# A change to a kernel

A Trainium2 kernel in raw Bass. Each change is traced through the code before it is run; then its result is given, and at the end why.

## The inputs

From the reference program:

~~~python
kernel_name = 'mk_vit_tower_d1_tok_img1024_r4_e381e9'
~~~

The reference program's inputs, by name, type and shape:

~~~text
x: float32 [64, 3, 96, 96]
L0_tok_W: float32 [256, 768]
L0_tok_b: float32 [256]
L0_tok_cls_token: float32 [1, 1, 256]
L0_tok_pos_embedding: float32 [1, 37, 256]
L0_attn_Wq: float32 [256, 1024]
L0_attn_bq: float32 [1024]
L0_attn_Wk: float32 [256, 1024]
L0_attn_bk: float32 [1024]
L0_attn_Wv: float32 [256, 1024]
L0_attn_bv: float32 [1024]
L0_attn_Wo: float32 [1024, 256]
L0_attn_bo: float32 [256]
L0_ffn_q_node_w: float32 [15, 256]
L0_ffn_q_node_b: float32 [15]
L0_ffn_q_w1: float32 [16, 256, 64]
L0_ffn_q_b1: float32 [16, 64]
L0_ffn_q_w2: float32 [16, 64, 256]
L0_ffn_q_b2: float32 [16, 256]
L0_ffn_k_node_w: float32 [15, 256]
L0_ffn_k_node_b: float32 [15]
L0_ffn_k_w1: float32 [16, 256, 64]
L0_ffn_k_b1: float32 [16, 64]
L0_ffn_k_w2: float32 [16, 64, 256]
L0_ffn_k_b2: float32 [16, 256]
L0_ffn_v_node_w: float32 [15, 256]
L0_ffn_v_node_b: float32 [15]
L0_ffn_v_w1: float32 [16, 256, 64]
L0_ffn_v_b1: float32 [16, 64]
L0_ffn_v_w2: float32 [16, 64, 256]
L0_ffn_v_b2: float32 [16, 256]
~~~

## The kernel

This version passes the check below. Parts that the changes do not touch are left out, as marked.

~~~python
import concourse.bass as bass
from concourse import mybir
from contextlib import ExitStack
import numpy as np
IMAGES, CHANNELS, SIDE, PATCH, D = 64, 3, 96, 16, 256
PATCHES = (SIDE // PATCH) ** 2
PER_TILE = 3
ROWS = PER_TILE * (PATCHES + 1) + 1
TILES = -(-IMAGES // PER_TILE)
GT = 4
GROUPS = -(-TILES // GT)
TAIL = TILES - GT * (GROUPS - 1)
W = GT * ROWS
KX = CHANNELS * PATCH * PATCH // 128
KD = D // 128
HEADS, HD = 16, 64
PAIRS = HEADS // 2
# ... lines 18 to 27 left out
WT = 2 * GT * KX * ROWS
WQ = WT + 2 * KX * D
WSIZE = 2 * KD * INNER
WK, WV, WO = WQ + WSIZE, WQ + 2 * WSIZE, WQ + 3 * WSIZE
ARENA = WO + WSIZE
W1 = [0, WQ, WV]
W2 = [WSIZE, WK, WO]
STAGE = 1024
NODE_W = -1
PIECES, _at = [], 0
_HALVES = [(w, WSIZE // 2, half * STAGE, STAGE) for half in range(2) for w in (WV, WQ, WK, WO)]
_TREES = [(w, WSIZE // 2, half * STAGE, STAGE) for t in range(TREES) for w in (W1[t], W2[t]) for half in range(2)]
for _dst, _size, _off, _n in [(WT, KX * D, 0, STAGE), (WT, KX * D, STAGE, KX * D - STAGE), *_HALVES,
                              (NODE_W, KD * 128, 0, KD * 128), *_TREES]:
    PIECES.append((_at, _n, _dst, _size, _off))
    _at += _n
WT_PIECES = 2
HALF_PIECES = 4
P1_PIECES = WT_PIECES + 2 * HALF_PIECES + 1
SLOTS = 4
EARLY = P1_PIECES + 4
CONSTS = 4
CONSTS2 = 5
def first_group(g):
    return isinstance(g, int) and g == 0
def build_program(nc, x, weights, pos, tok, ident, mask, mask_bias, bv, bo, cols, e_mask, b1, b2, steer, out):
    f32, f32r, bf16 = mybir.dt.float32, mybir.dt.float32r, mybir.dt.bfloat16
    ALU, ACT, AX = mybir.AluOpType, mybir.ActivationFunctionType, mybir.AxisListType
    R = ROWS
    HW = GT * R // 2
    with ExitStack() as ctx:
        def sb(name, shape, dt=f32):
            return ctx.enter_context(nc.sbuf_tensor("sb_" + name, shape, dt))
        def sem(name):
            return ctx.enter_context(nc.semaphore(name))
        arena = sb("arena", [128, ARENA], f32r)
        node_w = sb("node_w", [128, 2, KD, 128], f32r)
        xT = sb("xT", [128, 2, KD, W], f32r)
        pairT = sb("pairT", [128, 3, 2, W], f32r)
        e_sb = sb("e_sb", [128, TREES, HID], bf16)
        b2_sb = sb("b2_sb", [128, TREES, D], f32r)
        routeT = sb("routeT", [128, W], bf16)
        selT = sb("selT", [128, W], f32r)
        bitsT = sb("bitsT", [128, W], bf16)
        steer_sb = sb("steer_sb", [128, 256], bf16)
        x_raw = sb("x_raw", [128, GT, KX * R])
        x_flat = x_raw[:, :, :].rearrange("p t n -> p (t n)")
        h_all = sb("h_all", [128, TILES, D])
        xn = sb("xn", [R, GT, D])
        q_pad = sb("q_pad", [128, 2, 2, GT, 2, R], f32r)
        k_high = sb("k_high", [128, 2, W], f32r)
        v_sb = sb("v_sb", [128, 2, GT, D])
        s_sb = sb("s_sb", [128, 2, GT, 2 * R])
        bv_sb = sb("bv_sb", [R, INNER])
        bo_sb = sb("bo_sb", [R, D])
        pos_sb = sb("pos_sb", [R, D])
        mask_sb = sb("mask_sb", [R, R])
        maskb_sb = sb("maskb_sb", [R, R])
        id_sb = sb("id_sb", [128, 128])
# ... lines 87 to 93 stand in the diff
        var2 = sb("var2", [R, TILES])
        std2 = sb("std2", [R, TILES])
        rstd2 = sb("rstd2", [R, TILES])
        neg_max = sb("neg_max", [R, GT])
        row_sum = sb("row_sum", [R, GT])
        row_inv = sb("row_inv", [R, GT])
        h_stage = h_all[:, 3 * GT:5 * GT, :].rearrange("p t n -> p (t n)")
        k_low = pairT[:, 2, :, :]
        first_stage = h_all[:, GT:5 * GT, :].rearrange("p t n -> p (t n)")
        v_stage = v_sb[:, :, :, :].rearrange("p a t n -> p a (t n)")
        s_stage = s_sb[:, :, :, :].rearrange("p a t n -> p (a t n)")
        qT = x_flat[:, 0:2 * KD * W].rearrange("p (z k w) -> p z k w", z=2, k=KD)
        soft_in = s_sb[0:R, 0, 0:2, :].rearrange("p a b -> p (a b)")
        probs = s_sb[0:R, 0, 2:4, :].rearrange("p a b -> p (a b)")
        probsT = s_sb[0:R, 1, 0:2, :].rearrange("p a b -> p (a b)")
        v2 = v_sb[0:R, 0, :, :]
        out_sb = v_sb[0:R, 1, :, :]
        banks = [ctx.enter_context(nc.psum_tensor(f"bank{i}", [128, 512], f32)) for i in range(8)]
        ring = banks[0:2]
        wo_acc = banks[2:4]
        s_ps = banks[4:6]
# ... lines 115 to 126 left out
        staged = [sem(f"staged{i}") for i in range(SLOTS)]
# ... lines 128 to 132 left out
        x_lo = sem("x_lo")
        tok_done = sem("tok_done")
        h_ready = sem("h_ready")
        stat_step = sem("stat_step")
# ... lines 137 to 145 left out
        v_ready = sem("v_ready")
        q_done = sem("q_done")
# ... lines 148 to 150 left out
        k_done = sem("k_done")
        k_ready = sem("k_ready")
# ... lines 153 to 158 left out
        h2_ready = sem("h2_ready")
# ... lines 160 to 181 left out
        def part(base, size, low):
            return arena[:, base + low * size:base + (low + 1) * size]
        def tok_w(k, low):
            return part(WT, KX * D, low)[:, k * D:(k + 1) * D]
        def in_w(base, k, c, n, low):
            at = c // 512 * STAGE + k * 512 + c % 512
            return part(base, KD * INNER, low)[:, at:at + n]
        def out_w(base, c, m, n, low):
            return part(base, CH * D, low)[:, c * D + m:c * D + m + n]
# ... lines 191 to 195 left out
        def slot(i):
            n = PIECES[i][1]
            if i < P1_PIECES:
                at, arrived, turn = i % SLOTS, staged, i // SLOTS + 1
                dst = first_stage[:, at * STAGE:at * STAGE + n]
            elif i < EARLY:
                at, arrived, turn = (i - P1_PIECES) % 2, staged2, (i - P1_PIECES) // 2 + 1
                dst = x_flat[:, at * STAGE:at * STAGE + n]
            else:
                at, arrived, turn = (i - EARLY) % 2, staged3, (i - EARLY) // 2 + 1
                dst = (v_stage[:, 1, 0:n], s_stage[:, 0:n])[at]
            return dst, arrived[at], 16 * turn
        PRODUCTS = [(0, 0), (0, 1), (1, 0)]
        def tiles_of(g, lo, n):
            return bass.ds(g * GT + lo, n)
        def embed_bank(nt, tp):
            return ring[tp if nt == GT else 1]
# ... lines 213 to 220 stand in the diff
            return (i,) if first_group(g) and j <= 5 else ()
        def for_groups(eng, body):
            body(0, GT, GT)
            with eng.Fori(1, GROUPS - 2) as g:
                body(g, GT, GT)
            body(GROUPS - 2, GT, TAIL)
            body(GROUPS - 1, TAIL, 0)
        block = ctx.enter_context(nc.Block())
        @block.sync
        def _(sp):
            def load_x(g, half):
                sp.dma_start(x_raw[:, 2 * half:2 * half + 2, :],
                             x[tiles_of(g, 2 * half, 2), :, :].rearrange("t p n -> p t n")).then_inc(x_loaded[half], 16)
            def load_piece(i):
                at, n, _, _, _ = PIECES[i]
                dst, arrived, _ = slot(i)
                if SLOTS <= i < P1_PIECES:
                    sp.wait_ge(piece_lo, i + 1 - SLOTS)
                if P1_PIECES + 2 <= i < EARLY or i >= EARLY + 2:
                    sp.wait_ge(piece_lo, i - 1)
                sp.dma_start(dst, weights[:, at:at + n]).then_inc(arrived, 16)
            load_piece(0)
            load_x(0, 0)
            load_piece(1)
            load_x(0, 1)
            for i in range(WT_PIECES, SLOTS):
                load_piece(i)
# ... lines 248 to 258 stand in the diff
            sp.wait_ge(x_lo, 2 * (GROUPS - 1))
            load_x(GROUPS - 1, 0)
            sp.wait_ge(x_lo, 2 * (GROUPS - 1) + 1)
            for i in range(P1_PIECES, EARLY):
                load_piece(i)
            sp.wait_ge(o_done, PAIRS * (2 * (GROUPS - 1) + TAIL // 2))
            for i in range(EARLY, len(PIECES)):
                load_piece(i)
            def store(g, nt):
                sp.wait_ge(out_ready, 2 * g + nt // 2)
                sp.dma_start(out[tiles_of(g, 0, nt), :, :].rearrange("t p n -> p t n"),
                             out_sb[:, 0:nt, :]).then_inc(stored, 16)
            with sp.Fori(0, GROUPS - 1) as g:
                store(g, GT)
            store(GROUPS - 1, TAIL)
            sp.wait_ge(stored, 16 * GROUPS)
        @block.gpsimd
        def _(pool):
            nc.gpsimd.memset(q_pad[:, :, :, :, :, :].bitcast(f32), 0.0).then_inc(prelude, 1)
            def split_biases():
                b1_raw = h_stage[0:TREES, 0:HID]
                b2_raw = h_stage[:, STAGE:STAGE + TREES * D]
# ... lines 281 to 305 left out
            def add_bo(g, nt):
                pool.wait_ge(xn_ready, g + 1)
                h = h_all[0:R, tiles_of(g, 0, nt), :]
                nc.gpsimd.tensor_tensor(h, h, bo_sb[:, :].unsqueeze(1).to_broadcast([R, nt, D]), ALU.add).then_inc(bo_added, 1)
            def x_split_lo(g, half):
                pool.wait_ge(x_hi, 2 * g + half + 1)
                n = 2 * KX * R
                nc.gpsimd.tensor_tensor(arena[:, XLO + half * n:XLO + (half + 1) * n],
                                        x_raw[:, 2 * half:2 * half + 2, :].rearrange("p t n -> p (t n)"),
                                        arena[:, XHI + half * n:XHI + (half + 1) * n].bitcast(f32),
                                        ALU.subtract).then_inc(x_lo, 1)
# ... lines 317 to 321 left out
            with pool.Fori(2, GROUPS - 1) as g:
# ... lines 323 to 337 left out
            def normalise(g, nt):
                pool.wait_ge(rstd2_ready, g + 1)
                pool.wait_ge(t_done, KD * (GROUPS + g))
                cut = tiles_of(g, 0, nt)
                nc.gpsimd.tensor_tensor(xn[:, 0:nt, :], h_all[0:R, cut, :], mean2[:, cut].unsqueeze(2).to_broadcast([R, nt, D]),
                                        ALU.subtract).then_inc(centred, 1)
                pool.wait_ge(centred, g + 1)
                nc.gpsimd.tensor_tensor(xn[:, 0:nt, :], xn[:, 0:nt, :], rstd2[:, cut].unsqueeze(2).to_broadcast([R, nt, D]),
# ... lines 346 to 349 left out
            pool.wait_ge(tok_done, 2 * (GROUPS - 1) + TAIL // 2)
# ... lines 351 to 354 left out
            with pool.Fori(1, GROUPS - 1) as g:
# ... lines 356 to 358 left out
        def _(act):
# ... lines 360 to 363 left out
            def x_split_hi(g, half):
                act.wait_ge(x_loaded[half], 16 * (g + 1))
                if not first_group(g):
                    act.wait_ge(tok_done, 2 * g)
# ... lines 368 to 371 left out
            def root(g, nt):
                act.wait_ge(var_ready, g + 1)
                nc.scalar.activation(std[:, 0:nt], mv[:, 0:nt, 1], ACT.Sqrt).then_inc(std_ready, 1)
            def transposed_hi(n, nt):
                for k in range(KD):
                    act.wait_ge(t_done, KD * n + k + 1)
                    nc.scalar.activation(xT[:, 0, k, 0:nt * R], ring[k][:, 0:nt * R], ACT.Copy).then_inc(xT_hi, 1)
            def q_evac_hi(g, nt, j):
                act.wait_ge(q_done, PAIRS * g + j + 1)
# ... lines 381 to 388 left out
            def k_evac_hi(g, nt, j):
                act.wait_ge(k_done, PAIRS * g + j + 1)
# ... lines 391 to 397 left out
                    for half in range(2):
                        rows = slice(HD * half, HD * (half + 1))
                        src = o_ps[tp][rows, 0:2 * HW].rearrange("p (t h r) -> p t h r", t=2, h=2)
                        last = nc.scalar.activation(
                            pairT[rows, j % 2, 0, tp * HW:(tp + 1) * HW].rearrange("p (t r) -> p t r", r=R),
                            src[:, :, half, :], ACT.Copy)
                    last.then_inc(o_hi, 1)
            for i in (0, 1):
                split_hi(i)
                x_split_hi(0, i)
            for i in range(2, 6):
                split_hi(i)
            root(0, GT)
            transposed_hi(0, GT)
# ... lines 412 to 418 stand in the diff
                    for i in late_pieces(g, j):
# ... lines 420 to 436 stand in the diff
                nc.scalar.activation(std2[:, tiles_of(g, 0, nt)], var2[:, tiles_of(g, 0, nt)], ACT.Sqrt).then_inc(std2_ready, 1)
            for_groups(act, attention)
            root2(GROUPS - 1, TAIL)
            def hidden_hi(g, nt, s):
                act.wait_ge(up_done, 3 * CH * g + s + 1)
                if s >= 3:
                    act.wait_ge(down_done, 3 * CH * g + s - 2)
                nc.scalar.activation(pairT[:, s % 3, 0, 0:nt * R], hid_ps[s % 3][:, 0:nt * R], ACT.Relu).then_inc(hid_hi, 1)
            def probs_out(g, nt):
                act.wait_ge(pt_done, g + 1)
                nc.scalar.activation(probsT[:, 0:nt * R], ring[1][0:R, 0:nt * R], ACT.Copy).then_inc(pt_ready, 1)
            def ffn(g, nt, nxt, first=False):
                for s in range(TREES * CH + 2):
                    if s < TREES * CH:
                        hidden_hi(g, nt, s)
                    if first and s % 2 == 0 and EARLY + s // 2 < len(PIECES):
                        if s == 0:
                            act.wait_ge(piece_lo, EARLY)
                            act.wait_ge(q_done, PAIRS * GROUPS)
                            act.wait_ge(k_done, PAIRS * GROUPS)
# ... lines 457 to 477 left out
            with act.Fori(1, GROUPS - 2) as g:
                ffn(g, GT, GT)
            ffn(GROUPS - 2, GT, TAIL)
            ffn(GROUPS - 1, TAIL, 0)
            exps(GROUPS - 1, TAIL)
            probs_out(GROUPS - 1, TAIL)
        @block.vector
        def _(dve):
            def split_lo(i):
                src, _, _ = slot(i)
                dve.wait_ge(piece_hi, i + 1)
                nc.vector.tensor_tensor(piece_dst(i, 1), src, piece_dst(i, 0).bitcast(f32),
                                        ALU.subtract).then_inc(piece_lo, 1)
            def x_split_lo(g, half):
                dve.wait_ge(x_hi, 2 * g + half + 1)
                n = 2 * KX * R
                nc.vector.tensor_tensor(arena[:, XLO + half * n:XLO + (half + 1) * n],
# ... lines 495 to 524 stand in the diff
                    last = nc.vector.tensor_scalar(xn[:, t, :], h_all[0:R, tiles_of(g, t, 1), :].rearrange("p t n -> p (t n)"),
                                                   mv[:, t, 0:1], rstd[:, t:t + 1], ALU.subtract, ALU.mult)
                last.then_inc(xn_ready, 1)
            def transposed_lo(n, nt):
                for k in range(KD):
                    dve.wait_ge(xT_hi, KD * n + k + 1)
                    nc.vector.tensor_tensor(xT[:, 1, k, 0:nt * R], ring[k][:, 0:nt * R],
                                            xT[:, 0, k, 0:nt * R].bitcast(f32), ALU.subtract).then_inc(xT_lo, 1)
            def v_evac(g, nt, quarter, tp):
                if quarter >= 2:
                    dve.wait_ge(o_done, 2 * PAIRS * g + nt // 2 * (2 * quarter - 2))
                dve.wait_ge(v_done, PAIRS * g + nt // 2 * quarter + tp + 1)
                nc.vector.tensor_tensor(v_sb[0:R, quarter % 2, 2 * tp:2 * tp + 2, :],
                                        v_bank(nt, quarter, tp)[0:R, :].rearrange("p (t n) -> p t n", t=2),
                                        bv_sb[:, quarter * D:(quarter + 1) * D].unsqueeze(1).to_broadcast([R, 2, D]),
                                        ALU.add).then_inc(v_ready, 1)
            def q_evac_lo(g, nt, j):
                dve.wait_ge(q_hi, PAIRS * g + j + 1)
                for half in range(2):
                    rows = slice(HD * half, HD * (half + 1))
                    last = nc.vector.scalar_tensor_tensor(q_pad[rows, 1, j % 2, 0:nt, half, :],
# ... lines 546 to 548 left out
                                                          ALU.add, ALU.subtract)
                last.then_inc(q_ready, 1)
            def k_evac_lo(g, nt, j):
                dve.wait_ge(k_hi, PAIRS * g + j + 1)
                nc.vector.scalar_tensor_tensor(k_low[:, j % 2, 0:nt * R], qk_banks(nt, j)[1][:, 0:nt * R],
                                               cols_sb[:, PAIRS + j:PAIRS + j + 1], k_high[:, j % 2, 0:nt * R].bitcast(f32),
                                               ALU.add, ALU.subtract).then_inc(k_ready, 1)
            def s_evac(g, nt, j):
                if j >= 2:
                    dve.wait_ge(o_done, 2 * PAIRS * g + nt // 2 * (j - 1))
                for tp in range(nt // 2):
                    dve.wait_ge(s_done, 2 * PAIRS * g + nt // 2 * j + tp + 1)
                    nc.vector.tensor_tensor(s_sb[0:R, j % 2, 2 * tp:2 * tp + 2, :].rearrange("p t (h r) -> p (t h) r", h=2),
                                            s_ps[tp][0:R, 0:2 * HW].rearrange("p (b r) -> p b r", r=R),
                                            mask_sb[:, :].unsqueeze(1).to_broadcast([R, 4, R]), ALU.mult).then_inc(s_ready, 1)
# ... lines 564 to 568 left out
                        src = o_ps[tp][rows, 0:2 * HW].rearrange("p (t h r) -> p t h r", t=2, h=2)
                        cut = slice(tp * HW, (tp + 1) * HW)
                        last = nc.vector.tensor_tensor(
                            pairT[rows, j % 2, 1, cut].rearrange("p (t r) -> p t r", r=R), src[:, :, half, :],
                            pairT[rows, j % 2, 0, cut].bitcast(f32).rearrange("p (t r) -> p t r", r=R), ALU.subtract)
                    last.then_inc(o_lo, 1)
            def residual(g, nt):
                dve.wait_ge(wo_done, PAIRS * (g + 1))
                dve.wait_ge(bo_added, g + 1)
                for tp in range(nt // 2):
                    h = h_all[0:R, tiles_of(g, 2 * tp, 2), :]
                    nc.vector.tensor_tensor(h, wo_acc[tp][0:R, :].rearrange("p (t n) -> p t n", t=2), h, ALU.add).then_inc(h2_ready, 1)
            def moments2(g, nt):
                dve.wait_ge(h2_ready, 2 * g + nt // 2)
                nc.vector.memset(bearer[:, 0:1], 0.0)
# ... lines 584 to 590 stand in the diff
                    last = nc.vector.bn_aggr(mv[:, t, :], stats[:, t, :])
                last.then_inc(stat_step, 1)
                dve.wait_ge(stat_step, base + 2)
                nc.vector.tensor_copy(mean2[:, tiles_of(g, 0, nt)], mv[:, 0:nt, 0])
                nc.vector.tensor_scalar(var2[:, tiles_of(g, 0, nt)], mv[:, 0:nt, 1], EPS, None, ALU.add).then_inc(var2_ready, 1)
            def invert2(g, nt):
                dve.wait_ge(std2_ready, g + 1)
                nc.vector.reciprocal(rstd2[:, tiles_of(g, 0, nt)], std2[:, tiles_of(g, 0, nt)]).then_inc(rstd2_ready, 1)
            def route_bits(g, nt):
                dve.wait_ge(score_done, g + 1)
                nc.vector.tensor_scalar(bitsT[:, 0:nt * R], side[:, 0:nt * R], cols_sb[:, 2 * PAIRS:2 * PAIRS + 1], 0.0,
                                        ALU.add, ALU.is_ge).then_inc(bits_ready, 1)
            def route(g, nt):
                for n, (dst, src) in enumerate(((routeT, ring[1]), (selT, side))):
                    dve.wait_ge(count_done, 2 * g + n + 1)
                    nc.vector.tensor_scalar(dst[:, 0:nt * R], src[:, 0:nt * R], cols_sb[:, 2 * PAIRS + 1 + n:2 * PAIRS + 2 + n],
                                            None, ALU.is_ge).then_inc(route_ready, 1)
            for i in (0, 1):
                split_lo(i)
                x_split_lo(0, i)
            for i in (2, 3):
                split_lo(i)
# ... lines 613 to 619 stand in the diff
            transposed_lo(0, GT)
            split_lo(5)
            dve.wait_ge(consts2, 16 * CONSTS2)
            for tp in range(2):
                v_evac(0, GT, 0, tp)
# ... lines 625 to 631 stand in the diff
                                v_evac(g, nt, j // 2, tp)
                        if j == 5 and nxt:
                            if first_group(g):
# ... lines 635 to 641 stand in the diff
                        transposed_lo(g + 1, nxt or GT)
                    if j < PAIRS + 1:
# ... lines 644 to 671 stand in the diff
            moments2(GROUPS - 1, TAIL)
            invert2(GROUPS - 1, TAIL)
            def hidden_lo(g, nt, s):
                dve.wait_ge(hid_hi, 3 * CH * g + s + 1)
                nc.vector.scalar_tensor_tensor(pairT[:, s % 3, 1, 0:nt * R], hid_ps[s % 3][:, 0:nt * R], 0.0,
                                               pairT[:, s % 3, 0, 0:nt * R].bitcast(f32), ALU.max, ALU.subtract).then_inc(hid_lo, 1)
            def softmax_in(g, nt):
                dve.wait_ge(att_done, g + 1)
                nc.vector.scalar_tensor_tensor(soft_in[:, 0:nt * R].rearrange("p (t r) -> p t r", r=R),
                                               ring[0][0:R, 0:nt * R].rearrange("p (t r) -> p t r", r=R), float(D) ** -0.5,
                                               maskb_sb[:, :].unsqueeze(1).to_broadcast([R, nt, R]),
                                               ALU.mult, ALU.add).then_inc(soft_step, 1)
                dve.wait_ge(soft_step, 3 * g + 1)
                nc.vector.tensor_reduce(row_inv[:, 0:nt], soft_in[:, 0:nt * R].rearrange("p (t r) -> p t r", r=R),
# ... lines 686 to 688 left out
            def finish(g, nt):
# ... lines 690 to 692 left out
                if not first_group(g):
                    dve.wait_ge(stored, 16 * g)
                for tp in range(nt // 2):
                    dve.wait_ge(av_done, 2 * g + tp + 1)
                    for t in (2 * tp, 2 * tp + 1):
                        last = nc.vector.scalar_tensor_tensor(out_sb[:, t, :], ring[tp][0:R, t % 2 * D:(t % 2 + 1) * D],
                                                              row_inv[:, t:t + 1],
                                                              h_all[0:R, tiles_of(g, t, 1), :].rearrange("p t n -> p (t n)"),
                                                              ALU.mult, ALU.add)
# ... lines 702 to 720 left out
            with dve.Fori(1, GROUPS - 2) as g:
# ... lines 722 to 727 left out
        def _(pe):
            def embed(g, nt):
                for t in range(nt):
                    if t % 2 == 0:
                        pe.wait_ge(x_lo, 2 * g + t // 2 + 1)
                    for k in range(KX):
                        if first_group(g) and t == 0 and k * D % STAGE == 0:
                            pe.wait_ge(piece_lo, k * D // STAGE + 1)
                        for n, (a, b) in enumerate(PRODUCTS):
                            at = (XLO if a else XHI) + t * KX * R + k * R
                            last = nc.tensor.matmul(embed_bank(nt, t // 2)[0:R, t % 2 * D:(t % 2 + 1) * D], arena[:, at:at + R],
                                                    tok_w(k, b), start=(k == n == 0), stop=(k == KX - 1 and n == 2),
                                                    skip_group_check=True)
                    if t % 2:
                        last.then_inc(tok_done, 1)
            def turn(n, nt):
                pe.wait_ge(xn_ready, n + 1)
                for k in range(KD):
                    for t in range(nt):
                        last = nc.tensor.transpose(ring[k][:, t * R:(t + 1) * R], xn[:, t, k * 128:(k + 1) * 128],
                                                   id_sb[0:R, 0:R])
                    last.then_inc(t_done, 1)
            def values(g, nt, quarter, tp):
                bank = v_bank(nt, quarter, tp)
                if quarter == 0:
# ... lines 753 to 760 stand in the diff
                    n = 0
                    for k in range(KD):
                        for a, b in PRODUCTS:
                            last = nc.tensor.matmul(bank[0:R, t % 2 * D:(t % 2 + 1) * D],
                                                    xT[:, a, k, t * R:(t + 1) * R], in_w(WV, k, quarter * D, D, b),
                                                    start=(n == 0), stop=(n == 5), skip_group_check=True)
                            n += 1
                last.then_inc(v_done, 1)
            def project(nt, j, which, base, done):
                bank = qk_banks(nt, j)[which]
                n = 0
                for k in range(KD):
                    for a, b in PRODUCTS:
                        last = nc.tensor.matmul(bank[:, 0:nt * R], in_w(base, k, 128 * j, 128, a),
# ... lines 775 to 787 stand in the diff
                for t in range(nt):
                    if t % 2 == 0:
                        if j:
                            pe.wait_ge(s_ready, 2 * PAIRS * g + nt // 2 * (j - 1) + t // 2 + 1)
                    for n, (a, b) in enumerate(PRODUCTS):
                        last = nc.tensor.matmul(s_ps[t // 2][0:R, t % 2 * 2 * R:(t % 2 + 1) * 2 * R],
                                                (k_low if a else k_high)[:, j % 2, t * R:(t + 1) * R],
                                                q_pad[:, b, j % 2, t, :, :].rearrange("p h r -> p (h r)"),
                                                start=(n == 0), stop=(n == 2), skip_group_check=True)
                    if t % 2:
                        last.then_inc(s_done, 1)
            def mix(g, nt, j):
                pe.wait_ge(v_ready, PAIRS * g + nt // 2 * (j // 2 + 1))
                for t in range(nt):
# ... lines 802 to 810 left out
            def project_out(g, nt, j):
                pe.wait_ge(o_lo, 2 * PAIRS * g + nt // 2 * (j + 1))
                if j == 0 and not first_group(g):
                    pe.wait_ge(h2_ready, 2 * g)
                for t in range(nt):
                    for n, (a, b) in enumerate(PRODUCTS):
                        last = nc.tensor.matmul(wo_acc[t // 2][0:R, t % 2 * D:(t % 2 + 1) * D],
                                                pairT[:, j % 2, a, t * R:(t + 1) * R], out_w(WO, j, 0, D, b),
# ... lines 819 to 821 left out
            def node_scores(g, nt):
                if first_group(g):
# ... lines 824 to 829 left out
                                                start=(n == 0), stop=(n == 5))
                        n += 1
                last.then_inc(score_done, 1)
            def path_counts(g, nt):
                pe.wait_ge(bits_ready, g + 1)
                nc.tensor.matmul(ring[1][:, 0:nt * R], steer_sb[:, 0:128], bitsT[:, 0:nt * R],
                                 start=True, stop=True).then_inc(count_done, 1)
                nc.tensor.matmul(side[:, 0:nt * R], steer_sb[:, 128:256], bitsT[:, 0:nt * R],
                                 start=True, stop=True).then_inc(count_done, 1)
            embed(0, GT)
            pe.wait_ge(consts, 16 * CONSTS)
            turn(0, GT)
            pe.wait_ge(prelude, 1)
            pe.wait_ge(piece_lo, WT_PIECES + 1)
# ... lines 844 to 854 stand in the diff
                        pe.wait_ge(piece_lo, WT_PIECES + (HALF_PIECES if j > 3 else 0) + 4)
                    if j < PAIRS:
                        if j % 2 == 0:
                            for tp in range(nt // 2):
                                values(g, nt, j // 2, tp)
                        if j == 5 and nxt:
                            pe.wait_ge(q_ready, PAIRS * g + j)
# ... lines 862 to 871 stand in the diff
                            pe.wait_ge(q_ready, PAIRS * g + j)
                        project(nt, j, 0, WQ, q_done)
# ... lines 874 to 883 stand in the diff
                            pe.wait_ge(k_ready, PAIRS * g + j)
                        project(nt, j, 1, WK, k_done)
                    if j == 8:
                        pe.wait_ge(q_ready, PAIRS * (g + 1))
                        pe.wait_ge(k_ready, PAIRS * (g + 1))
                        turn(g + 1, nxt or GT)
# ... lines 890 to 908 stand in the diff
            def up(g, nt, s):
                tree, c = s // CH, s % CH
                if s >= 3:
                    pe.wait_ge(hid_lo, 3 * CH * g + s - 2)
                elif not first_group(g):
                    pe.wait_ge(hid_lo, 3 * CH * g)
                n = 0
                for k in range(KD):
                    for a, b in PRODUCTS:
                        nc.tensor.matmul(hid_ps[s % 3][:, 0:nt * R], in_w(W1[tree], k, 128 * c, 128, a),
                                         xT[:, b, k, 0:nt * R], start=(n == 0), stop=False)
                        n += 1
                if s == 0:
                    pe.wait_ge(route_ready, 2 * g + 2)
                nc.tensor.matmul(hid_ps[s % 3][:, 0:nt * R], e_sb[:, tree, 128 * c:128 * (c + 1)], routeT[:, 0:nt * R],
                                 start=False, stop=True).then_inc(up_done, 1)
            def down_step(g, nt, s):
# ... lines 926 to 929 left out
                elif c == 0 and not first_group(g):
# ... lines 931 to 940 left out
                else:
                    for t in range(nt):
                        acc = down[t // 2][0:R, t % 2 * D:(t % 2 + 1) * D]
                        for n, (a, b) in enumerate(PRODUCTS):
                            last = nc.tensor.matmul(acc, pairT[:, s % 3, a, t * R:(t + 1) * R], out_w(W2[tree], c, 0, D, b),
# ... lines 946 to 950 left out
            def attend(g, nt):
                pe.wait_ge(down_q, 2 * (g + 1))
                for t in range(nt):
                    for k in range(KD):
                        last = nc.tensor.matmul(ring[0][0:R, t * R:(t + 1) * R], qT[:, 0, k, t * R:(t + 1) * R],
# ... lines 956 to 958 left out
            def turn_probs(g, nt):
                pe.wait_ge(exp_ready, g + 1)
                for t in range(nt):
                    last = nc.tensor.transpose(ring[1][0:R, t * R:(t + 1) * R], probs[:, t * R:(t + 1) * R], id_sb[0:R, 0:R])
                last.then_inc(pt_done, 1)
            def weigh(g, nt):
                pe.wait_ge(pt_ready, g + 1)
                pe.wait_ge(down_v, g + 1)
                for t in range(nt):
                    last = nc.tensor.matmul(ring[t // 2][0:R, t % 2 * D:(t % 2 + 1) * D], probsT[:, t * R:(t + 1) * R],
# ... lines 969 to 972 left out
            def ffn(g, nt, nxt, first=False):
                for s in range(TREES * CH + 2):
# ... lines 975 to 978 left out
                    if first and s == 2:
                        pe.wait_ge(h2_ready, 2 * (GROUPS - 1) + TAIL // 2)
# ... lines 981 to 995 left out
                elif not first:
# ... lines 997 to 1001 left out
            with pe.Fori(1, GROUPS - 2) as g:
# ... lines 1003 to 1007 left out
def launch_arrays(i):
# ... lines 1009 to 1025 left out
    attn = {WQ: by_halves(i["L0_attn_Wq"]), WK: by_halves(i["L0_attn_Wk"]), WV: by_halves(i["L0_attn_Wv"]),
            WO: chunks(i["L0_attn_Wo"])}
    ffn = {}
    for t, c in enumerate(trees):
        ffn[W1[t]] = by_halves(i[f"L0_ffn_{c}_w1"].transpose(1, 0, 2).reshape(D, HID))
        ffn[W2[t]] = chunks(i[f"L0_ffn_{c}_w2"].reshape(HID, D))
# ... lines 1032 to 1035 left out
    pos = np.zeros((2, ROWS, D), f)
# ... lines 1037 to 1063 left out
    b2 = np.zeros((128, TREES, D), f)
# ... lines 1065 to 1074 left out
def kernel(**inputs):
# ... lines 1076 to 1080 left out
    out = nc.dram_tensor("out", (TILES, ROWS, D), mybir.dt.float32, kind="ExternalOutput").ap()
    build_program(nc, *args.values(), out)
    got = run_bass_kernel_spmd(nc, [arrays], core_ids=[0]).results[0]["out"]
    patch_rows, real = PER_TILE * PATCHES, PER_TILE * (PATCHES + 1)
    patches = got[:, :patch_rows].reshape(TILES * PER_TILE, PATCHES, D)
    return np.concatenate([got[:, patch_rows:real].reshape(TILES * PER_TILE, 1, D), patches], 1)[:IMAGES]
~~~

## The check

Each version is built for the chip and then run in the instruction-level simulator with its race detector on. The run must end, and the outputs must be finite and agree with the reference within bounds. A version can fail by a data race, a semaphore race, a deadlock, NaN or inf, wrong values, a read of memory that it has not written, or a refusal by the build. The simulator fills memory that was never written with NaN and refuses most reads of bytes that still belong to an earlier tile.

## Change 1, to the kernel above

~~~diff
--- before.py
+++ after.py
@@ -87,7 +87,7 @@
         cols_sb = sb("cols_sb", [128, 2 * PAIRS + 3])
         stats = sb("stats", [R, GT, 6])
         mv = sb("mv", [R, GT, 2])
-        bearer = sb("bearer", [R, 2])
+        bearer = sb("bearer", [R, 3])
         std = sb("std", [R, GT])
         rstd = sb("rstd", [R, GT])
         mean2 = sb("mean2", [R, TILES])
@@ -213,8 +213,10 @@
         def v_bank(nt, quarter, tp):
             if nt == GT:
                 return ring[tp]
-            return wo_acc[1] if quarter else ring[1]
+            return wo_acc[1] if quarter >= 2 else ring[1]
         def qk_banks(nt, j):
+            if j == 0:
+                return s_ps[0], s_ps[1]
             return (s_ps[1], o_ps[1]) if nt < GT and j % 2 else (ring[0], ring[1])
         def late_pieces(g, j):
             i = P1_PIECES - 5 + j - 1
@@ -248,11 +250,15 @@
             for dst, src in ((pos_sb, pos), (xn[:, 0, :], tok), (id_sb, ident), (cols_sb, cols)):
                 sp.dma_start(dst[:, :], src[:, :]).then_inc(consts, 16)
             for i in range(SLOTS, P1_PIECES):
+                if i == 2 * SLOTS:
+                    sp.wait_ge(x_lo, 2)
+                    load_x(1, 0)
+                    load_x(1, 1)
                 load_piece(i)
                 if i == SLOTS:
                     for dst, src in ((bo_sb, bo), (bv_sb, bv), (mask_sb, mask), (maskb_sb, mask_bias), (steer_sb, steer)):
                         sp.dma_start(dst[:, :], src[:, :]).then_inc(consts2, 16)
-            with sp.Fori(1, GROUPS - 1) as g:
+            with sp.Fori(2, GROUPS - 1) as g:
                 sp.wait_ge(x_lo, 2 * g)
                 load_x(g, 0)
                 load_x(g, 1)
@@ -412,7 +418,7 @@
             q_evac_hi(0, GT, 0)
             k_evac_hi(0, GT, 0)
             def attention(g, nt, nxt):
-                for j in range(1, PAIRS + 3):
+                for j in range(1, PAIRS + 2):
                     if j < PAIRS:
                         q_evac_hi(g, nt, j)
                         k_evac_hi(g, nt, j)
@@ -420,17 +426,16 @@
                         split_hi(i)
                     if j in (1, 2) and 2 * (j - 1) < nxt:
                         x_split_hi(g + 1, j - 1)
-                    if j == 7 and nxt:
-                        root(g + 1, nxt)
                     if j == 8:
                         transposed_hi(g + 1, nxt or GT)
-                    if 2 <= j < PAIRS + 2:
+                    if j >= 2:
                         o_evac_hi(g, nt, j - 2)
-                    if j == 3 and not first_group(g):
+                    if j == 4 and not first_group(g):
                         root2(g - 1, GT)
+                    if j == 6 and nxt:
+                        root(g + 1, nxt)
                     if j == PAIRS + 1 and nxt:
                         q_evac_hi(g + 1, nxt, 0)
-                    if j == PAIRS + 2 and nxt:
                         k_evac_hi(g + 1, nxt, 0)
             def root2(g, nt):
                 act.wait_ge(var2_ready, g + 1)
@@ -495,30 +500,33 @@
                                         x_raw[:, 2 * half:2 * half + 2, :].rearrange("p t n -> p (t n)"),
                                         arena[:, XHI + half * n:XHI + (half + 1) * n].bitcast(f32),
                                         ALU.subtract).then_inc(x_lo, 1)
-            def embed(g, nt):
-                for tp in range(nt // 2):
-                    dve.wait_ge(tok_done, 2 * g + tp + 1)
-                    nc.vector.tensor_tensor(h_all[0:R, tiles_of(g, 2 * tp, 2), :],
-                                            embed_bank(nt, tp)[0:R, :].rearrange("p (t n) -> p t n", t=2),
-                                            pos_sb[:, :].unsqueeze(1).to_broadcast([R, 2, D]), ALU.add).then_inc(h_ready, 1)
-            def moments(g, nt):
-                base = 0 if first_group(g) else 5 * g - 2
-                dve.wait_ge(h_ready, 2 * g + nt // 2)
-                nc.vector.memset(bearer[:, 0:1], 0.0)
-                for t in range(nt):
+            def embed(g, nt, tp):
+                dve.wait_ge(tok_done, 2 * g + tp + 1)
+                nc.vector.tensor_tensor(h_all[0:R, tiles_of(g, 2 * tp, 2), :],
+                                        embed_bank(nt, tp)[0:R, :].rearrange("p (t n) -> p t n", t=2),
+                                        pos_sb[:, :].unsqueeze(1).to_broadcast([R, 2, D]), ALU.add).then_inc(h_ready, 1)
+            def half_moments(g, tp):
+                dve.wait_ge(h_ready, 2 * g + tp + 1)
+                nc.vector.memset(bearer[:, tp:tp + 1], 0.0)
+                for t in (2 * tp, 2 * tp + 1):
                     last = nc.vector.bn_stats(stats[:, t, :], h_all[0:R, tiles_of(g, t, 1), :].rearrange("p t n -> p (t n)"))
                 last.then_inc(stat_step, 1)
-                dve.wait_ge(stat_step, base + 1)
-                nc.vector.memset(bearer[:, 1:2], 0.0)
+            def moments(g, nt):
+                base = 2 if first_group(g) else 6 * g - 2 + nt // 2
+                if not first_group(g):
+                    for tp in range(nt // 2):
+                        half_moments(g, tp)
+                dve.wait_ge(stat_step, base)
+                nc.vector.memset(bearer[:, 2:3], 0.0)
                 for t in range(nt):
                     last = nc.vector.bn_aggr(mv[:, t, :], stats[:, t, :])
                 last.then_inc(stat_step, 1)
-                dve.wait_ge(stat_step, base + 2)
+                dve.wait_ge(stat_step, base + 1)
                 nc.vector.tensor_scalar(mv[:, 0:nt, 1], mv[:, 0:nt, 1], EPS, None, ALU.add).then_inc(var_ready, 1)
             def normalise(g, nt):
                 dve.wait_ge(std_ready, g + 1)
                 nc.vector.reciprocal(rstd[:, 0:nt], std[:, 0:nt]).then_inc(stat_step, 1)
-                dve.wait_ge(stat_step, 3 if first_group(g) else 5 * g + 1)
+                dve.wait_ge(stat_step, 4 if first_group(g) else 6 * g + nt // 2)
                 if not first_group(g):
                     dve.wait_ge(t_done, KD * g)
                 for t in range(nt):
@@ -584,7 +592,7 @@
                 for t in range(nt):
                     last = nc.vector.bn_stats(stats[:, t, :], h_all[0:R, tiles_of(g, t, 1), :].rearrange("p t n -> p (t n)"))
                 last.then_inc(stat_step, 1)
-                base = 5 * g + (6 if nt == GT else 3)
+                base = 6 * g + (8 if nt == GT else 3)
                 dve.wait_ge(stat_step, base + 1)
                 nc.vector.memset(bearer[:, 1:2], 0.0)
                 for t in range(nt):
@@ -613,7 +621,9 @@
             dve.wait_ge(consts, 16 * CONSTS)
             nc.vector.tensor_tensor(pos_sb[:, :], pos_sb[:, :], xn[:, 0, :], ALU.add).then_inc(pos_ready, 1)
             dve.wait_ge(pos_ready, 1)
-            embed(0, GT)
+            for tp in range(2):
+                embed(0, GT, tp)
+                half_moments(0, tp)
             moments(0, GT)
             normalise(0, GT)
             split_lo(4)
@@ -625,7 +635,7 @@
             q_evac_lo(0, GT, 0)
             k_evac_lo(0, GT, 0)
             def attention(g, nt, nxt):
-                for j in range(1, PAIRS + 3):
+                for j in range(1, PAIRS + 2):
                     if j < PAIRS:
                         if j % 2 == 0:
                             for tp in range(nt // 2):
@@ -635,7 +645,8 @@
                                 dve.wait_ge(piece_lo, P1_PIECES - 2)
                             else:
                                 dve.wait_ge(bias_rows, 16 * 3 * TREES)
-                            embed(g + 1, nxt)
+                            for tp in range(nxt // 2):
+                                embed(g + 1, nxt, tp)
                         q_evac_lo(g, nt, j)
                         k_evac_lo(g, nt, j)
                     if j == 8:
@@ -644,28 +655,26 @@
                         s_evac(g, nt, j - 1)
                     for i in late_pieces(g, j):
                         split_lo(i)
-                    if j == 1 and not first_group(g):
+                    if j == 2 and not first_group(g):
                         residual(g - 1, GT)
+                    if j == 6 and nxt:
+                        moments(g + 1, nxt)
                     if j == 7 and nxt:
                         normalise(g + 1, nxt)
                     if j == PAIRS + 1 and nxt:
-                        v_evac(g + 1, nxt, 0, 0)
+                        for tp in range(nxt // 2):
+                            v_evac(g + 1, nxt, 0, tp)
                     elif j == PAIRS + 1:
                         route_bits(0, GT)
-                    if 2 <= j < PAIRS + 2:
+                    if j >= 2:
                         o_evac_lo(g, nt, j - 2)
                     if j == PAIRS + 1 and nxt:
                         q_evac_lo(g + 1, nxt, 0)
-                    if j == PAIRS + 2 and nxt:
-                        if nxt == GT:
-                            v_evac(g + 1, nxt, 0, 1)
                         k_evac_lo(g + 1, nxt, 0)
-                    if j == 2 and not first_group(g):
+                    if j == 3 and not first_group(g):
                         moments2(g - 1, GT)
-                    if j == 4 and not first_group(g):
+                    if j == 5 and not first_group(g):
                         invert2(g - 1, GT)
-                    if j == 6 and nxt:
-                        moments(g + 1, nxt)
             for_groups(dve, attention)
             route(0, GT)
             residual(GROUPS - 1, TAIL)
@@ -753,8 +762,6 @@
                     pe.wait_ge(xT_lo, KD * (g + 1))
                 elif nt == GT:
                     pe.wait_ge(k_ready if tp else q_ready, PAIRS * g + 2 * quarter)
-                elif quarter == 1:
-                    pe.wait_ge(h2_ready, 2 * g)
                 else:
                     pe.wait_ge(v_ready, PAIRS * g + quarter)
                 for t in (2 * tp, 2 * tp + 1):
@@ -775,13 +782,6 @@
                                                 xT[:, b, k, 0:nt * R], start=(n == 0), stop=(n == 5))
                         n += 1
                 last.then_inc(done, 1)
-            def project_q0(g, nt):
-                if nt == GT:
-                    pe.wait_ge(v_ready, PAIRS * g + 1)
-                project(nt, 0, 0, WQ, q_done)
-            def project_k0(g, nt):
-                pe.wait_ge(v_ready, PAIRS * g + nt // 2)
-                project(nt, 0, 1, WK, k_done)
             def scores(g, nt, j):
                 pe.wait_ge(q_ready, PAIRS * g + j + 1)
                 pe.wait_ge(k_ready, PAIRS * g + j + 1)
@@ -844,11 +844,11 @@
             for tp in range(2):
                 values(0, GT, 0, tp)
             pe.wait_ge(piece_lo, WT_PIECES + 2)
-            project_q0(0, GT)
+            project(GT, 0, 0, WQ, q_done)
             pe.wait_ge(piece_lo, WT_PIECES + 3)
-            project_k0(0, GT)
+            project(GT, 0, 1, WK, k_done)
             def attention(g, nt, nxt):
-                for j in range(1, PAIRS + 3):
+                for j in range(1, PAIRS + 2):
                     if first_group(g) and j == PAIRS // 2:
                         pe.wait_ge(piece_lo, WT_PIECES + HALF_PIECES + 3)
                     if first_group(g) and j in (3, 3 + PAIRS // 2):
@@ -862,10 +862,12 @@
                             pe.wait_ge(k_ready, PAIRS * g + j)
                             embed(g + 1, nxt)
                         if nt < GT:
-                            if j >= 2:
+                            if j == 1:
+                                pe.wait_ge(k_ready, PAIRS * g + 1)
+                            elif j >= 3:
                                 pe.wait_ge(q_ready, PAIRS * g + j - 1)
-                        elif j % 2 == 0:
-                            pe.wait_ge(v_ready, PAIRS * g + j + 1)
+                        elif j < 2 or j % 2 == 0:
+                            pe.wait_ge(v_ready, PAIRS * g + j // 2 * 2 + 1)
                         elif j == 5 and nxt == GT:
                             pe.wait_ge(h_ready, 2 * (g + 1) + 1)
                         else:
@@ -874,10 +876,12 @@
                         if j == 1 and not first_group(g):
                             project_out(g - 1, GT, PAIRS - 1)
                         if nt < GT:
-                            if j >= 2:
+                            if j == 2:
+                                pe.wait_ge(v_ready, PAIRS * g + 2)
+                            elif j >= 3:
                                 pe.wait_ge(k_ready, PAIRS * g + j - 1)
-                        elif j % 2 == 0:
-                            pe.wait_ge(v_ready, PAIRS * g + j + 2)
+                        elif j < 2 or j % 2 == 0:
+                            pe.wait_ge(v_ready, PAIRS * g + j // 2 * 2 + 2)
                         elif j == 5 and nxt:
                             pe.wait_ge(h_ready, 2 * (g + 1) + nxt // 2)
                         else:
@@ -890,19 +894,18 @@
                     if j < PAIRS + 1:
                         scores(g, nt, j - 1)
                     if j == PAIRS + 1 and nxt:
-                        values(g + 1, nxt, 0, 0)
+                        for tp in range(nxt // 2):
+                            values(g + 1, nxt, 0, tp)
                     elif j == PAIRS + 1:
                         node_scores(0, GT)
-                    if 2 <= j < PAIRS + 2:
+                    if j >= 2:
                         mix(g, nt, j - 2)
                     if j == PAIRS + 1 and nxt:
-                        project_q0(g + 1, nxt)
-                    if 3 <= j < PAIRS + 2:
+                        project(nxt, 0, 0, WQ, q_done)
+                    if j >= 3:
                         project_out(g, nt, j - 3)
-                    if j == PAIRS + 2 and nxt:
-                        if nxt == GT:
-                            values(g + 1, nxt, 0, 1)
-                        project_k0(g + 1, nxt)
+                    if j == PAIRS + 1 and nxt:
+                        project(nxt, 0, 1, WK, k_done)
             for_groups(pe, attention)
             path_counts(0, GT)
             project_out(GROUPS - 1, TAIL, PAIRS - 1)
~~~

### Trace

1. Hunks in order.
 - `bearer`: 2 to 3 columns.
 - `v_bank`, `qk_banks`: the tail's quarter 1 moves from `wo_acc[1]` to `ring[1]`; `j == 0` uses `s_ps[0], s_ps[1]`.
 - sync: group 1's `x_raw` loads move to before piece 8; the loop starts at 2.
 - scalar: `attention` loses trip `PAIRS + 2`; `root2` moves to j=4, `root` to j=6, `k_evac_hi(g+1, 0)` to j=9.
 - vector: `embed` takes a `tp`; `half_moments` is new; `moments` and `normalise` get new `stat_step` thresholds.
 - vector: `moments2` gets a new `base`.
 - vector prologue and `attention`: embed and half moments interleave; `residual` at j=2, `moments2` at j=3, `invert2` at j=5, `moments` earlier within j=6, both `v_evac` at j=9.
 - tensor: `values` drops the `h2_ready` branch; `project_q0` and `project_k0` go, with their `v_ready` waits; waits at j=1 and in the tail change; quarter 0 and both j=0 projections fit into j=9.

2. Constants: TILES = 22, GT = 4, GROUPS = 6, TAIL = 2, ROWS = 112, W = 448, PAIRS = 8. `for_groups` runs attention for g=0, loop g=1..3, g=4 with `nxt` = 2, and g=5 with `nt` = 2, `nxt` = 0.

3. Early x load. At piece 8, sync runs `sp.wait_ge(x_lo, 2)`. Can that block the pieces that feed it? Pieces 4 to 7 wait only for `piece_lo` 1 to 4, which vector produces from pieces 0 to 3; its `x_split_lo(0, 0)` and `x_split_lo(0, 1)` come after `split_lo(0)` and `split_lo(1)`. So `x_lo` reaches 2 independently of piece 8. Both x halves have then been read, and `x_raw` may be overwritten. The loop then loads groups 2..4 with `x_lo >= 2g`, and the last group has its own code. This closes.

4. Banks of the j=0 projections. At j=9, PE runs `values(g+1, nxt, 0, tp)`, `mix(g, nt, 7)`, then q into `s_ps[0]`. Could `s_evac(g, 7)` still be reading `s_ps`? `mix` uses the evacuated scores, but its waits lie partly in lines left out, so that order cannot be quoted. In the next group, `scores(g, nt, 0)` overwrites `s_ps` only after `q_ready >= 8g + 1` and `k_ready >= 8g + 1`, increments made by the vector evacuations, which follow scalar's through `q_hi` and `k_hi`. That direction closes.

5. Ring banks in a full group. Quarter 0 sits in `ring[0]`, `ring[1]`. Project j=1 q waits `v_ready >= 8g + 1`, and k waits `8g + 2`: both halves of quarter 0 evacuated. Values of quarter 1 wait `q_ready`, `k_ready >= 8g + 2`; then project j=2 waits `v_ready` 8g+3 and 8g+4. All correct.

6. Tail banks, g=5. j=1 uses `(s_ps[1], o_ps[1])`; q waits `k_ready >= 41`, so k of j=0 has left `s_ps[1]`, and `scores(g, nt, 0)` in the tail only uses `s_ps[0]`. Quarter 1 enters `ring[1]` after `v_ready >= 41`; k of j=2 enters `ring[1]` after `v_ready >= 42`. Correct. For later quarters `wo_acc[1]` is untouched by the tail's `wo_acc[t // 2]` (t below 2), and PE's j=3 `project_out(5, 2, 0)` waits `h2_ready >= 10`, the residual of group 4, before j=4 brings quarter 2. The removed wait is covered.

7. `v_sb` slot 0 at j=9: `v_evac(g+1, nxt, 0, tp)` has no `o_done` wait. The last readers of quarter 2 are `mix(g, 4)` and `mix(g, 5)`, at PE j=6 and j=7, ahead of `values(g+1, ...)` in PE's stream. The Trainium skill (TensorE page) states that matmuls complete in program order, so `v_done` implies those reads are over. Closed.

8. Does `residual` at j=2 block PE? It needs `wo_done` from `project_out(g-1, GT, 7)`, at PE j=1. PE waits for `h2_ready` only at j=3. Vector's j=2 work needs nothing from PE's j=3. No cycle. `moments2` j=3, `root2` j=4, `invert2` j=5 follow in order; `moments` and `root` meet at j=6.

9. `stat_step` is a cumulative counter, so its value is run by hand. Increments: each `half_moments` 1, the `bn_aggr` in `moments` 1, the reciprocal in `normalise` 1, `moments2` 2.
 - Prologue: halves 1, 2; `moments(0)` waits 2, aggr 3, waits 3; reciprocal 4, `normalise` waits 4.
 - attention(0): halves 5, 6; base = 6·1 − 2 + 2 = 6; aggr 7, wait 7; reciprocal 8, wait 6 + 2 = 8.
 - attention(1): `moments2(0, GT)`, base = 8: stats 9, wait 9; aggr 10, wait 10. `moments(2)`: halves 12, base 12, aggr 13; reciprocal 14, wait 14.
 - attention(2): `moments2(1)`, base 14, ends at 16; `moments(3)` and `normalise(3)` end at 20.
 - attention(3): `moments2(2)`, base 20, ends at 22; group 4 ends at 26.
Every wait meets the exact count so far.

10. Now the tail's statistics. In attention(4), `moments2(3, GT)` has base 26 and ends at 28. `moments(5, 2)` then executes `for tp in range(nt // 2)` once: 29. Its base is 30 − 2 + 1 = 29, correct; aggr 30, wait 30; reciprocal 31, and `normalise` waits 30 + 1 = 31, correct.

11. In attention(5), at j=3, vector calls `moments2(g - 1, GT)`, that is `moments2(4, GT)`. The line is `base = 6 * g + (8 if nt == GT else 3)`, giving 24 + 8 = 32. The count on entry is 31, and the `bn_stats` group's `last.then_inc(stat_step, 1)` makes it 32. The next line is `dve.wait_ge(stat_step, base + 1)`, a wait for 33. The increment to 33 would come from the `bn_aggr` after that wait, in the same stream. Can anyone else supply it? All printed `stat_step` increments are vector's, already counted. In the passing code the same point enters at 5·5 + 1 = 26 with base 5·4 + 6 = 26, exact; a tail group gave three increments like a full one, whereas now it gives one fewer.

12. Cross-check with the last call: `moments2(5, TAIL)` has base 30 + 3 = 33, which equals 31 + 2, the count after a completed `moments2(4)`. So that constant accounts for the short tail and the one for group 4 does not; the count 31 is confirmed.

13. Consequence: vector stops in attention(5), j=3, before `o_evac_lo(5, 2, 1)`. PE's later `project_out` for that j waits on `o_lo`, then scalar and the stores wait as well. No path raises `stat_step`.

14. Remaining places: `bearer` columns 0..2 are in bounds with shape `[R, 3]`; `stats` and `mv` are waited through `stat_step` between stages; `root` writes `std` after `var_ready`.

15. Weighing. The overstated threshold is met on every schedule and never satisfied. The one order not fully visible is `s_ps` reuse behind `mix`, merely possible and without printed evidence of a fault. The forecast is a hang on the vector engine in the tail group, at the wait for `stat_step` 33 with the semaphore at 32.

Verdict before the run: it deadlocks (chance of passing: 3 in 100).

### Result

The version deadlocked.

~~~text
DeadlockException: Deadlock detected!
simulate(): machine quiescent with 21 timeline(s) still parked — deadlock:
  core 0 I-118: parked on SemWait { wait: SyncWait { sync_type: semaphore, id: 142, ant_name: Some("o_done"), wait_mode: sem_ge_imm, wait_value: Some(88), wait_reg: None }, receive_overhead_ns: 0 }
  core 0 I-2111: parked on SemWait { wait: SyncWait { sync_type: semaphore, id: 123, ant_name: Some("stat_step"), wait_mode: sem_ge_imm, wait_value: Some(33), wait_reg: None }, receive_overhead_ns: 7 }
  core 0 I-251: parked on SemWait { wait: SyncWait { sync_type: semaphore, id: 117, ant_name: Some("piece_hi"), wait_mode: sem_ge_imm, wait_value: Some(16), wait_reg: None }, receive_overhead_ns: 35 }
[cut]
~~~

## Trying a fix

Step 11 found it: `stat_step` 33 is vector's wait in `moments2(4, GT)`. The parked `o_done` 88 is sync's later wait; the message is cut there. The repair must base group 4 on 31, because group 5 has one half; the other printed thresholds match their counts.

~~~diff
--- before.py
+++ after.py
@@ -587,5 +587,5 @@
                     h = h_all[0:R, tiles_of(g, 2 * tp, 2), :]
                     nc.vector.tensor_tensor(h, wo_acc[tp][0:R, :].rearrange("p (t n) -> p t n", t=2), h, ALU.add).then_inc(h2_ready, 1)
-            def moments2(g, nt):
+            def moments2(g, nt, after=0):
                 dve.wait_ge(h2_ready, 2 * g + nt // 2)
                 nc.vector.memset(bearer[:, 0:1], 0.0)
@@ -593,5 +593,5 @@
                     last = nc.vector.bn_stats(stats[:, t, :], h_all[0:R, tiles_of(g, t, 1), :].rearrange("p t n -> p (t n)"))
                 last.then_inc(stat_step, 1)
-                base = 6 * g + (8 if nt == GT else 3)
+                base = 6 * g + (6 + after // 2 if nt == GT else 3)
                 dve.wait_ge(stat_step, base + 1)
                 nc.vector.memset(bearer[:, 1:2], 0.0)
@@ -673,5 +673,5 @@
                         k_evac_lo(g + 1, nxt, 0)
                     if j == 3 and not first_group(g):
-                        moments2(g - 1, GT)
+                        moments2(g - 1, GT, nt)
                     if j == 5 and not first_group(g):
                         invert2(g - 1, GT)
~~~

With `nt` of the following group passed in, full groups keep `6 * g + 8`, and group 4 gets 24 + 7 = 31. Its waits become 32 and 33, both reached by increments already issued. The final call enters at 33, which its unchanged base expects. No increment, buffer or order changes. The remaining risk is a fault behind the hang, in the tail's bank reuse or in left-out lines; the printed waits there appear sufficient. Chance of passing: 90 in 100.

The patched version passed the check.

The run confirms that base 31 ends the hang and that no second fault stood behind it in the simulator; the patched version was not run on a chip. The patch cures the fault: two waits are lowered to counts that their own stages reach. It adds no order and gives up no part of the change. The run did not test the change's other hunks alone. The printed lines show no other `stat_step` threshold to mend. One remark made before this run was loose: the printed message is not cut at `o_done` 88 but after the third parked wait, for `piece_hi` 16.

## Why change 1 failed

A wait whose only remaining increment stands behind it in its own engine's stream cannot end, and a chip would hang there too. This follows from the code: vector alone supplies the printed `stat_step` increments.

Before the change, `moments` counted once for the `bn_stats` of a whole group. A tail group therefore gave as many increments as a full one, and one constant served every call of `moments2` with `nt == GT`.

The trace in hindsight. Steps 9 to 11 decided it. Step 13 is false where it says "before `o_evac_lo(5, 2, 1)`": in vector's trip j=3 that call stands ahead of `moments2`, so it was already issued. The first `o_evac_lo` cut off is `o_evac_lo(5, 2, 2)` at j=4. Its follow-on, "PE's later `project_out` for that j waits on `o_lo`", is wrong for the same j: `project_out(5, 2, 1)` waits for `o_lo` 82, which `o_evac_lo(5, 2, 1)` supplies. The finding does not rest on it.

Step 4 left the order of `s_ps` reuse behind `mix` to lines left out. The patched version keeps that placement, so the simulator met no fault there; nothing more is settled for a chip.

To carry over. When a cumulative semaphore's increments per group come to depend on the group's size, recount every threshold for the short last group, including waits that belong to the full group before it but run after the short group's increments.
